# A change to a kernel

A Trainium2 kernel in raw Bass. Each change is traced through the code before it is run; then its result is given, and at the end why.

## The inputs

From the reference program:

~~~python
kernel_name = 'mk_hybrid_d1_jaxref_r8_7ec2b7'
~~~

The reference program's inputs, by name, type and shape:

~~~text
L0_attn_a_x: float32 [16, 512, 128]
L0_attn_a_W_qkv: float32 [384, 128]
L0_attn_a_b_qkv: float32 [384]
L0_attn_a_W_out: float32 [128, 128]
L0_attn_a_b_out: float32 [128]
L0_attn_a_W_gate: float32 [128, 128]
L0_attn_a_b_gate: float32 [128]
L0_attn_a_scale_gain: float32 [11, 16]
L0_attn_a_W_qscale: float32 [11, 8]
L0_attn_a_identity_bypass: float32 [16]
L0_attn_b_A: float32 [128, 128]
L0_attn_b_B: float32 [128, 128]
L0_attn_b_C: float32 [128, 128]
L0_attn_b_gamma: float32 [128]
L0_attn_b_beta: float32 [128]
L0_ffn_Wg: float32 [8, 128]
L0_ffn_W1: float32 [8, 128, 512]
L0_ffn_b1: float32 [8, 512]
L0_ffn_W2: float32 [8, 512, 128]
L0_ffn_b2: float32 [8, 128]
~~~

## The kernel

This version passes the check below. Parts that the changes do not touch are left out, as marked.

~~~python
from collections import namedtuple
from contextlib import ExitStack
import numpy as np
import concourse.bass as bass
from concourse import mybir
F32 = mybir.dt.float32
F32R = mybir.dt.float32r
I32 = mybir.dt.int32
ACT = mybir.ActivationFunctionType
ALU = mybir.AluOpType
X_AXIS = mybir.AxisListType.X
ds = bass.ds
P = 128
NB, NT, D, H, NS, NE, NH = 16, 512, 128, 16, 11, 8, 512
HD = D // H
TILES = NB * NT // P
TT = P // NB
CT = 32
CW = CT * NB
TPC = CW // P
CHUNKS = NT // CT
HC = NH // P
EPS = 1e-5
D4 = [0.4829629131445341, 0.8365163037378079, 0.2241438680420134, -0.1294095225512604]
PACK = 8
Job = namedtuple("Job", "units chunks tiles slots")
def job(first, second=()):
    units = [(0, c) for c in first] + [(1, c) for c in second]
    tiles = len(units) * TPC
    return Job(units, len(units), tiles, tiles + NE - 1)
JOB = [job(range(0, 4)), job(range(4, 7)), job(range(7, 10), range(0, 1)), job(range(10, 13), range(1, 2)),
       job(range(13, 15), range(2, 4)), job(range(15, 16), range(4, 6)), job((), range(6, 12)), job((), range(12, 16))]
JOBS = len(JOB)
CHUNKS_BEFORE = [sum(x.chunks for x in JOB[:n]) for n in range(JOBS + 1)]
TILES_BEFORE = [sum(x.tiles for x in JOB[:n]) for n in range(JOBS + 1)]
SLOTS_BEFORE = [sum(x.slots for x in JOB[:n]) for n in range(JOBS + 1)]
WORDS = [-(-x.slots // PACK) for x in JOB]
WORDS_BEFORE = [sum(WORDS[:n]) for n in range(JOBS + 1)]
PREPS, SLOTS = CHUNKS_BEFORE[JOBS], SLOTS_BEFORE[JOBS]
GT, ST = max(x.tiles for x in JOB), max(x.slots for x in JOB)
JOB_OF_PREP = [n for n, x in enumerate(JOB) for _ in range(x.chunks)]
JOB_OF_SLOT = [n for n, x in enumerate(JOB) for _ in range(x.slots)]
PASS_OF_PREP, CHUNK_OF_PREP = zip(*(u for x in JOB for u in x.units))
PREP_OF = {u: p for p, u in enumerate(u for x in JOB for u in x.units)}
W_RING, LATE_RING, X_RING, XN_RING = 3, 8, 4, 4
PE_PACE = 0.93
IDLE_US, FILL_US, FILL_SHARE, FREE_US = 0.5, 0.15, 0.65, 1.0
LATE_JOB = 6
LATE = CHUNKS_BEFORE[LATE_JOB]
SLOT_BANK = [4, 5, 2, 3]
WIDE_JOB = 4
WIDE = SLOTS_BEFORE[WIDE_JOB]
def place(s):
    if s < WIDE:
        return s % 2
    return [2, 3, WIDE % 2, 1 - WIDE % 2][(s - WIDE) % 4]
def parts(s):
    return HC if s >= WIDE else 2
def prior(s):
    return next((m for m in range(s - 1, max(s - 5, -1), -1) if place(m) == place(s)), -1)
def uses(s):
    return sum(1 for m in range(s + 1) if place(m) == place(s))
POW = [1 << m for m in range(9)]
TRI = [3 << m for m in range(8)]
PAD = CW
RING = 13
NPROD, NTERM = 7, 4
Shift = namedtuple("Shift", "g m steps")
def active(i):
    last = CT * (i + 1) - 1
    g0 = [m for m in range(8) if POW[m] <= last]
    g1 = [m for m in range(8) if TRI[m] <= last]
    return g0, g1, POW[8] <= last
def products(i):
    g0, g1, g2 = active(i)
    by_quadrant = [0, 2, 4, 6, 1, 3, 5, 7]
    out = [Shift(0, m, POW[m]) for m in by_quadrant if m in g0] + [Shift(1, m, TRI[m]) for m in by_quadrant if m in g1]
    return out + ([Shift(2, 0, POW[8])] if g2 else []) + [Shift(None, 0, 0)]
def terms(i):
    g0, g1, g2 = active(i)
    out = [Shift(None, 0, 0)] + [Shift(0, m, POW[m]) for m in g0] + [Shift(1, m, TRI[m]) for m in g1[::-1]]
    return out + ([Shift(2, 0, POW[8])] if g2 else [])
def batches(i):
    g0, g1, g2 = active(i)
    out, at = [], 0
    for ms in (g0, g1):
        for odd in range(2):
            n = len([m for m in ms if m % 2 == odd])
            out.append(range(at, at + n))
            at += n
    return [x for x in out if len(x)]
def batch_of(i, j):
    return next(b for b, x in enumerate(batches(i)) if j in x)
def last_batch(i, g):
    return max(b for b, x in enumerate(batches(i)) if products(i)[x[0]].g == g)
def farthest(shifts):
    return next(j for j, s in enumerate(shifts) if s.steps == TRI[7])
def halves(i, g):
    n = len(active(i)[g])
    return [min(4, n)] + ([n - 4] if n > 4 else [])
def last_term(i, g=None):
    return max(j for j, s in enumerate(terms(i)) if g is None or s.g == g)
def window(i, steps):
    at = CW * i - NB * steps
    return PAD + (at - RING * CW if at >= (RING - 1) * CW and i >= RING else at)
STATS_GROUP = [(0, 1), (1, 4), (4, 8), (8, 12), (12, 16)]
GROUP_OF = [r for r, (lo, hi) in enumerate(STATS_GROUP) for _ in range(lo, hi)]
LAST_READS = [("product", CHUNKS - 1, len(products(CHUNKS - 1)) - 1), ("term", CHUNKS - 1, last_term(CHUNKS - 1))]
def timeline():
    made, todo = {}, {}
    def piece(engine, what, n, k, us, rank, after, lands=0.15, bank0=None):
        us = us * PE_PACE if engine == "PE" else us
        todo[what, n, k] = [engine, us, rank, [x for x in after if x is not None], lands, bank0]
    def past(what, n, k=0):
        return (what, n, k) if n >= 0 else None
    URGENT, USUAL = 0.0, 1.0
    for i in range(CHUNKS):
        prods, sums = products(i), terms(i)
        n = len(prods)
        before = i - 1
# ... lines 121 to 154 left out
        for g in (1, 0, 2):
            if g < 2 or g2:
                free = [("low", before, 2 * g + h) for h in range(len(halves(before, g)))] if i and g < 2 else [] if g < 2 else \
                    [("spread", before, last_term(before, 2)) if i and active(before)[2] else None]
                piece("PE", "rows", i, g, 0.8, USUAL,
                      [("scale", i, 1) if g == 1 else ("wshift", i, TPC - 1 if g == 0 else TPC)] + free, bank0=1)
# ... lines 161 to 184 left out
        for j, s in enumerate(sums):
# ... lines 186 to 190 left out
            piece("DVE", "term", i, j, 0.7, USUAL,
                  [("spread", i, j), ("vcopy", i, 0), ("add", before, last_term(before)) if i else None,
                   ("xT", i + 1, 0) if j == 3 and i + 1 < CHUNKS else None,
                   ("add", i, max(1, j - NTERM)) if j >= NTERM else None])
            if j:
# ... lines 196 to 204 left out
    for p in range(PREPS):
# ... lines 206 to 211 left out
        for k in range(TPC):
            piece("ACT", "pnorm", p, k, 0.29, rank,
                  [("pmom", p, 0)] + ([("scatter", old, JOB[old].tiles - 1)] if old is not None else [])
                  + (LAST_READS if p >= LATE else []))
        piece("PE", "pT", p, 0, 0.65, rank, [("pnorm", p, TPC - 1), past("plog", p - 1)], bank0=1)
        piece("ACT", "pcopy", p, 0, 0.62, rank, [("pT", p, 0)], bank0=0)
        piece("PE", "plog", p, 0, 1.05, rank, [("pcopy", p, 0), past("slots", n - 1)], bank0=1)
        piece("DVE", "plg", p, 0, 0.2, rank, [("plog", p, 0)], bank0=0)
    for n, x in enumerate(JOB):
        rank = USUAL
        last = CHUNKS_BEFORE[n + 1] - 1
# ... lines 223 to 298 left out
    can, free = {e: {} for e in engines}, {e: 0.0 for e in engines}
# ... lines 300 to 320 left out
        e, (at, _, _, key) = best
# ... lines 322 to 341 left out
ORDER, PLACE, TURN, BEGIN, WORK = timeline()
def fillings():
    out, end = {}, 0.0
    reader = {b: None for b in (1, 2, 3, 4, 5, 6, 7)}
    for key in ORDER["PE"]:
# ... lines 347 to 354 left out
        if what == "turn":
            reader.pop(SLOT_BANK[place(n)])
        elif what == "result" and k == parts(n) - 1:
            reader[SLOT_BANK[place(n)]] = "yadd", n, 0
        elif what == "rT":
# ... lines 360 to 362 left out
        elif what == "qproj":
            reader[1] = "product", n, len(products(n)) - 1
        elif what == "reduce" and k == 0:
            reader.pop(2)
            reader.pop(3)
        elif what == "spread" and k >= last_term(n) - 1:
            reader[2 + k % 2] = "term", n, k
        end = BEGIN[key] + WORK[key][1]
    return out
FILL = fillings()
def nth(what, n, k=0):
    return PLACE[what, n, k] + 1
def taken_before(what, n, k=0):
    return TURN[what, n, k]
def in_turn(what, n, k=0):
    return TURN[what, n, k] + 1
C_ID, C_UP, C_SEL = 0, 128, 256
C_REV = C_SEL + 64
C_KT = C_REV + NE
C_SI = C_KT + GT
C_PW = C_SI + ST
C_KEPT = C_PW + ST
C_BLK = C_KEPT
C_HM = C_BLK + P
C_ESEL = C_HM + H
C_ALL = C_ESEL + 4 * P
# ... lines 389 to 404 left out
class Steps:
    def __init__(self, eng, sem):
        self.eng, self.sem, self.n = eng, sem, 0
    def done(self, ins):
        ins.then_inc(self.sem, 1)
        self.n += 1
        return self.n
    def wait(self, n=None):
        self.eng.wait_ge(self.sem, self.n if n is None else n)
def build(nc, a, consts, out):
    with ExitStack() as ctx:
        def sb(name, shape, dt=F32):
            return ctx.enter_context(nc.sbuf_tensor(name, shape, dt))
        def sem(name):
            return ctx.enter_context(nc.semaphore(name))
        xs = [nc.dram_tensor(f"sorted_x{f}", (ST * P, D), F32, kind="Internal").ap() for f in range(2)]
        ys = [nc.dram_tensor(f"sorted_y{f}", (ST * P, D), F32, kind="Internal").ap() for f in range(2)]
        X = sb("X", [P, TILES * D])
        K = sb("K", [P, PAD + RING * CW])
        V = sb("V", [P, PAD + RING * CW])
# ... lines 425 to 484 left out
        ntl, ctl, bas = sb("ntl", [P, NE]), sb("ctl", [P, NE]), sb("bas", [P, NE])
        slot_i = sb("slot_i", [P, TILES_BEFORE[JOBS]], I32)
        te_i = sb("te_i", [1, SLOTS], I32)
        te_p = sb("te_p", [1, WORDS_BEFORE[JOBS]], I32)
# ... lines 489 to 496 left out
        prow, orow = row[:, 0:H * NS], row[:, H * NS:H * NS + D]
        mqs = K[:, late:late + H * NS]
        zero = K[:, late + 2 * CW:late + 3 * CW]
        bank = [ctx.enter_context(nc.psum_tensor(f"bank{j}", [P, 512], F32)) for j in range(8)]
        names = """consts_in weights_in w2_in b2_in norm_in filled wT_psum mqs_ready m_psum softplus setup_done zeros_written
            dve_step act_step pool_step h0_zero bank0_filled bank0_taken
            x_stats x_moments xn_ready q_psum shifted exp_done sums_inverted gains_ready scaled w_shifted
            products_ready reduced packed high_ready low_ready spread_ready terms_ready terms_added gated resid
            p_stats p_moments p_xn chosen slots_ready tiles_ready
            x_turned x_turned_copy hidden_ready gelu_ready y_psum y_ready y_added
            r_stats r_moments r_xn r_xT_psum r_xT r_xb step_psum h_ready r_y r_sum r_stats2 r_moments2 r_xn2 r_out
            out_stored""".split()
        S = {n: sem(n) for n in names}
        x_in = [sem(f"x_in{j}") for j in range(4)]
        xs_in = [sem(f"xs_in{u}") for u in range(X_RING)]
        w1_in = [sem(f"w1_in{u}") for u in range(W_RING)]
        w1_late_in = [sem(f"w1_late_in{u}") for u in range(LATE_RING)]
        ys_out = [sem(f"ys_out{u}") for u in range(4)]
        scattered = [sem(f"scattered{u}") for u in range(2)]
        back_in = [sem(f"back_in{u}") for u in range(2)]
        ident = cst[:, C_ID:C_ID + P]
        sel = [cst[:, C_SEL + 32 * s:C_SEL + 32 * s + 32] for s in range(2)]
        def x_dram(t, g):
            return t.rearrange("b (g t) d -> g t b d", t=TT)[g]
        def chunk_x(c):
            return X[:, c * CW:(c + 1) * CW]
        def tile(buf, k):
            return buf[:, k * P:(k + 1) * P]
        def by_dim(t):
            return t.rearrange("p (c d) -> p c d", d=D)
        def packed_experts(eng, n):
            words = range(WORDS_BEFORE[n], WORDS_BEFORE[n + 1])
            return [eng.value_load(te_p[:, x:x + 1], min_val=0, max_val=NE ** PACK - 1) for x in words]
        def expert(words, n, s):
            x = s - SLOTS_BEFORE[n]
            return (words[x // PACK] >> (3 * (x % PACK))) & (NE - 1)
        def first_matrix(n):
            late = n - SLOTS_BEFORE[LATE_JOB]
            if late < 0:
                return w1b[n % W_RING][:], w1_in[n % W_RING], 16 * (n // W_RING + 1)
            u = late % LATE_RING
            return K[:, u * NH:(u + 1) * NH], w1_late_in[u], 16 * (late // LATE_RING + 1)
        def normalised(p):
            return xnj[p % XN_RING] if p < LATE else V[:, (p - LATE) * CW:(p - LATE + 1) * CW]
        def of_part(n, k):
            return range(k * HC // parts(n), (k + 1) * HC // parts(n))
        def held(eng, value, top):
            return eng.snap(eng.to_reg(value), min_val=0, max_val=top)
        def tiles_scattered(n):
            return 16 * sum(JOB[m].tiles for m in range(n % 2, n + 1, 2))
        def stores_of_place(n, u):
            return 16 * sum(1 for s in range(SLOTS_BEFORE[n + 1]) if place(s) == u)
        block = ctx.enter_context(nc.Block())
        @block.sync
        def _(sp):
            sp.dma_start(cst[:], consts[:, 0:C_KEPT]).then_inc(S["consts_in"], 16)
            sp.dma_start(bload, consts[:, C_BLK:C_ESEL]).then_inc(S["consts_in"], 16)
            sp.dma_start(eload, consts[:, C_ESEL:C_ALL]).then_inc(S["consts_in"], 16)
            for c in range(CHUNKS):
                if c >= 4:
                    sp.wait_ge(x_in[c % 4], 16 * TPC * (c // 4))
                for k in range(TPC):
                    g = c * TPC + k
                    sp.dma_start(X[:, g * D:(g + 1) * D], x_dram(a["x"], g)).then_inc(x_in[c % 4], 16)
            sp.wait_ge(S["filled"], 1)
            for f in range(2):
                v = xs[f].rearrange("(t p) d -> p t d", p=P)
                for t in range(0, ST, 4):
                    x = min(4, ST - t)
                    sp.dma_start(v[:, t:t + x, :], by_dim(zero[:, 0:x * D])).then_inc(S["zeros_written"], 16)
            sp.dma_start(w2[:].rearrange("p (e c d) -> p e c d", e=NE, c=HC),
                         a["W2"].rearrange("e (c p) d -> p e c d", p=P)).then_inc(S["w2_in"], 16)
            sp.dma_start(b2bc[:], a["b2"].rearrange("e d -> (e d)").partition_broadcast(P)).then_inc(S["b2_in"], 16)
            for what, n, k in ORDER["SP"]:
                if what == "loadw":
                    late = n - SLOTS_BEFORE[LATE_JOB]
                    ring = LATE_RING if late >= 0 else W_RING
                    sp.wait_ge(S["tiles_ready"], JOB_OF_SLOT[n] + 1)
                    if late == 0:
                        sp.wait_ge(S["products_ready"], nth("product", CHUNKS - 1, len(products(CHUNKS - 1)) - 1))
                    elif n >= W_RING and not 0 < late < LATE_RING:
                        sp.wait_ge(S["hidden_ready"], nth("hidden", n - ring, parts(n - ring) - 1))
                    e = sp.value_load(te_i[:, n:n + 1], min_val=0, max_val=NE - 1)
                    buf, landed, _ = first_matrix(n)
                    sp.dma_start(buf, a["W1"][ds(e, 1), :, :].rearrange("a d h -> (a d) h")).then_inc(landed, 16)
                elif what == "loadx":
                    j = JOB_OF_SLOT[n]
                    s = n - SLOTS_BEFORE[j]
                    sp.wait_ge(scattered[j % 2], tiles_scattered(j))
                    if n >= X_RING:
                        sp.wait_ge(S["x_turned"], nth("turn", n - X_RING))
                    sp.dma_start(xsb[n % X_RING][:], xs[j % 2][s * P:(s + 1) * P, :]).then_inc(xs_in[n % X_RING], 16)
                elif what == "store":
                    j = JOB_OF_SLOT[n]
                    s = n - SLOTS_BEFORE[j]
                    sp.wait_ge(S["y_ready"], nth("yadd", n))
                    if j >= 2:
                        sp.wait_ge(S["y_added"], nth("gadd", CHUNKS_BEFORE[j - 1] - 1))
                    sp.dma_start(ys[j % 2][s * P:(s + 1) * P, :], ysb[place(n)][:]).then_inc(ys_out[place(n)], 16)
                elif what == "outst":
                    g = n * TPC + k
                    sp.wait_ge(S["y_added"], nth("gadd", PREP_OF[1, n]))
                    sp.dma_start(x_dram(out, g), X[:, g * D:(g + 1) * D]).then_inc(S["out_stored"], 16)
            sp.wait_ge(S["out_stored"], 16 * TILES)
        @block.gpsimd
        def _(pool):
            step = Steps(pool, S["pool_step"])
            for k, x in enumerate((-0.5, 0.5, 1.0 / D, EPS)):
                last = nc.gpsimd.memset(nums[:, k:k + 1], x)
# ... lines 606 to 608 left out
                def op(dst, x, y, o):
                    return nc.gpsimd.tensor_tensor(dst, x, y, o)
# ... lines 611 to 630 left out
            for what, n, k in ORDER["POOL"]:
                if what == "xmom":
                    lo, hi = STATS_GROUP[n]
                    pool.wait_ge(S["x_stats"], nth("xstats", hi - 1))
                    moments(xraw[:, 0:(hi - lo) * TPC * 6], xrs[:, lo * TPC:hi * TPC], xnm[:, lo * TPC:hi * TPC],
                            (hi - lo) * TPC).then_inc(S["x_moments"], 1)
                elif what == "add":
                    pool.wait_ge(S["terms_ready"], nth("term", n, k))
                    if k > 1:
                        pool.wait_ge(S["terms_added"], nth("add", n, k - 1))
                    elif n:
                        pool.wait_ge(S["bank0_filled"], in_turn("out", n - 1))
                    nc.gpsimd.tensor_tensor(acc[:], acc[:] if k > 1 else term[0][:], term[k % NTERM][:],
                                            ALU.add).then_inc(S["terms_added"], 1)
                elif what == "gmul":
                    pool.wait_ge(S["sums_inverted"], nth("grecip", n))
                    g3 = gains.rearrange("p (ch s) -> p ch s", s=NS)
                    nc.gpsimd.tensor_tensor(g3, g3, gmax.unsqueeze(2).broadcast_to([P, TPC * H, NS]), ALU.mult).then_inc(
                        S["gains_ready"], 1)
                elif what == "pmom":
                    pool.wait_ge(S["p_stats"], nth("pstats", n))
                    if n >= 2:
                        pool.wait_ge(S["p_xn"], nth("pnorm", n - 2, TPC - 1))
                    moments(praw[n % 2][:], prs[n % 2][:], pnm[n % 2][:], TPC).then_inc(S["p_moments"], 1)
                elif what == "scatter":
                    if k == 0:
                        pool.wait_ge(S["slots_ready"], n + 1)
                        if n >= 2:
                            pool.wait_ge(S["x_turned"], nth("turn", SLOTS_BEFORE[n - 1] - 1))
                        else:
                            pool.wait_ge(S["zeros_written"], 16 * 2 * -(-ST // 4))
                    at = TILES_BEFORE[n] + k
                    nc.gpsimd.indirect_dma_start(
                        out=xs[n % 2][0:JOB[n].slots * P, :], out_offset=bass.IndirectOffsetOnAxis(ap=slot_i[:, at:at + 1], axis=0),
                        in_=tile(normalised(CHUNKS_BEFORE[n] + k // TPC), k % TPC), in_offset=None).then_inc(scattered[n % 2], 16)
                elif what == "gather":
                    p = CHUNKS_BEFORE[n] + k // TPC
                    if k == 0:
                        for u in range(4):
                            if stores_of_place(n, u):
                                pool.wait_ge(ys_out[u], stores_of_place(n, u))
                    if k % TPC == 0 and p >= 2:
                        pool.wait_ge(S["y_added"], nth("gadd", p - 2))
                    at = TILES_BEFORE[n] + k
                    nc.gpsimd.indirect_dma_start(
                        out=tile(back[p % 2], k % TPC), out_offset=None, in_=ys[n % 2][0:JOB[n].slots * P, :],
                        in_offset=bass.IndirectOffsetOnAxis(ap=slot_i[:, at:at + 1], axis=0)).then_inc(back_in[p % 2], 16)
                elif what == "rmom":
                    pool.wait_ge(S["r_stats"], nth("rstats", n))
                    if n >= 2:
                        pool.wait_ge(S["r_xn"], nth("rnorm", n - 2, TPC - 1))
                    moments(rraw[n % 2][:], rrs[n % 2][:], rnm[n % 2][:], TPC).then_inc(S["r_moments"], 1)
                elif what == "rmom2":
                    pool.wait_ge(S["r_stats2"], nth("rstats2", n))
                    if n >= 2:
                        pool.wait_ge(S["r_xn2"], nth("rnorm2", n - 2, TPC - 1))
                    moments(rraw2[n % 2][:], rrs2[n % 2][:], rnm2[n % 2][:], TPC).then_inc(S["r_moments2"], 1)
        @block.scalar
        def _(act):
            def load(dst, src):
                act.dma_start(dst, src).then_inc(S["weights_in"], 16)
            for j in range(3):
                load(wload[:, j * D:(j + 1) * D], a["W_qkv"][j * D:(j + 1) * D, :])
            for j, n in enumerate(["W_gate", "W_out", "A", "B", "C"]):
                load(wload[:, (3 + j) * D:(4 + j) * D], a[n])
            load(small[0:NE, 0:D], a["Wg"])
            load(small[0:32, P:2 * P], a["b1"].rearrange("e (c p) -> (e c) p", p=P))
            with nc.allow_non_contiguous_dma(reason="a few small vectors become columns"):
                load(qkvb[:, 0:3], a["b_qkv"].rearrange("(a p) -> p a", p=P))
                load(qkvb[:, 3:4], a["b_gate"].rearrange("(p a) -> p a", a=1))
                load(byp[:, 0:1], bass.AP(a["identity_bypass"].tensor, 0, [[1, H], [0, HD], [1, 1]]))
                load(srows.rearrange("s (h i) -> s h i", i=HD),
                     bass.AP(a["W_qscale"].tensor, 0, [[HD, NS], [0, H], [1, HD]]))
                load(prow.rearrange("a (h s) -> a h s", h=H), bass.AP(a["scale_gain"].tensor, 0, [[0, 1], [1, H], [H, NS]]))
            for j, n in enumerate(["gamma", "beta"]):
                act.dma_start(gbrow[:, j * D:(j + 1) * D], a[n].partition_broadcast(P)).then_inc(S["norm_in"], 16)
# ... lines 707 to 717 left out
            def normalise(dst, src, rs, nm, k):
                return nc.scalar.activation(tile(dst, k), tile(src, k), ACT.Identity, bias=nm, scale=rs)
            for what, n, k in ORDER["ACT"]:
                if what == "xnorm":
                    if k == 0:
# ... lines 723 to 725 left out
                        if n >= 2:
                            act.wait_ge(S["terms_added"], nth("add", n - 2, last_term(n - 2)))
                    at = n * TPC + k
                    normalise(xn, chunk_x(n), xrs[:, at:at + 1], xnm[:, at:at + 1], k).then_inc(S["xn_ready"], 1)
                elif what == "xcopy":
                    act.wait_ge(S["bank0_filled"], in_turn("xT", n))
# ... lines 732 to 734 left out
                elif what in ("kcopy", "vcopy"):
# ... lines 736 to 742 left out
                    if n == 8:
                        act.wait_ge(S["zeros_written"], 16 * 2 * -(-ST // 4))
                    at = PAD + (n % RING) * CW
                    last = nc.scalar.activation(buf[:, at:at + CW], bank[0][:], ACT.Identity, bias=qkvb[:, j:j + 1])
                    if n == RING - 1:
                        last = nc.scalar.activation(buf[:, 0:PAD], bank[0][:], ACT.Identity, bias=qkvb[:, j:j + 1])
# ... lines 749 to 761 left out
                elif what == "rcopy":
                    act.wait_ge(S["bank0_filled"], in_turn("rows", n, k))
                    if n and k < 2:
                        act.wait_ge(S["low_ready"], max(nth("low", n - 1, 2 * k + h) for h in range(len(halves(n - 1, k)))))
                    elif n and active(n - 1)[2]:
                        act.wait_ge(S["spread_ready"], nth("spread", n - 1, last_term(n - 1, 2)))
                    h = P if k < 2 else H
                    nc.scalar.activation(wt[k][0:h, :], bank[0][0:h, :], ACT.Copy).then_inc(S["bank0_taken"], 1)
                elif what == "high":
                    g, h = divmod(k, 2)
                    act.wait_ge(S["packed"], nth("pack", n, g))
                    if n:
                        act.wait_ge(S["spread_ready"], nth("spread", n - 1, last_term(n - 1, g)))
                    own = slice(64 * h, 64 * h + H * halves(n, g)[h])
                    nc.scalar.activation(spreads[g][h][own, :], wt[g][own, :], ACT.Copy).then_inc(S["high_ready"], 1)
                elif what == "tanh":
                    act.wait_ge(S["bank0_filled"], in_turn("gatep", n))
                    if n:
                        act.wait_ge(S["gated"], nth("gate", n - 1))
                    nc.scalar.activation(th[:], bank[0][:], ACT.Tanh, scale=0.5, bias=halfgb[:]).then_inc(S["bank0_taken"], 1)
                elif what == "pnorm":
                    if k == 0:
                        act.wait_ge(S["p_moments"], nth("pmom", n))
                        if n >= LATE:
                            act.wait_ge(S["terms_ready"], nth("term", CHUNKS - 1, last_term(CHUNKS - 1)))
                        elif n >= XN_RING:
                            j = JOB_OF_PREP[n - XN_RING]
                            act.wait_ge(scattered[j % 2], tiles_scattered(j))
                    u = n % 2
                    normalise(normalised(n), chunk_x(CHUNK_OF_PREP[n]), prs[u][:, k:k + 1], pnm[u][:, k:k + 1],
                              k).then_inc(S["p_xn"], 1)
                elif what == "pcopy":
                    act.wait_ge(S["bank0_filled"], in_turn("pT", n))
                    nc.scalar.activation(pxT[:], bank[0][:], ACT.Copy).then_inc(S["bank0_taken"], 1)
                elif what == "turned":
                    act.wait_ge(S["x_turned"], nth("turn", n))
                    if prior(n) >= 0:
                        act.wait_ge(S["hidden_ready"], nth("hidden", prior(n), parts(prior(n)) - 1))
                    nc.scalar.activation(xTb[place(n)][:], bank[SLOT_BANK[place(n)]][:, 0:P], ACT.Copy).then_inc(S["x_turned_copy"], 1)
                elif what == "gelu":
                    j, u = JOB_OF_SLOT[n], place(n)
                    if j not in words:
                        act.wait_ge(S["tiles_ready"], j + 1)
                        words[j] = packed_experts(act, j)
                    if k == 0:
                        bias[n] = held(act, expert(words[j], j, n) * HC, (NE - 1) * HC)
# ... lines 808 to 810 left out
                    for c in of_part(n, k):
                        last = nc.scalar.activation(tile(hT[u], c), tile(bank[SLOT_BANK[u]], c), ACT.Gelu,
                                                    bias=b1T[:, ds(bias[n] + c, 1)])
                    last.then_inc(S["gelu_ready"], 1)
# ... lines 815 to 826 left out
                elif what == "state":
                    act.wait_ge(S["step_psum"], nth("step", n, k))
                    if k == 0 and n >= 2:
                        act.wait_ge(S["r_y"], nth("ry", n - 2))
                    cs = slice(k * NB, (k + 1) * NB)
# ... lines 832 to 838 left out
        def _(pe):
            pe.wait_ge(S["consts_in"], 48)
            pe.wait_ge(S["weights_in"], 16 * 15)
            for j in range(8):
                nc.tensor.transpose(tile(bank[j // 4], j % 4), tile(wload, j), ident)
            nc.tensor.transpose(bank[2][:, 0:NE], small[0:NE, 0:D], ident[0:NE, 0:NE])
            nc.tensor.transpose(bank[2][:, 32:64], small[0:32, P:2 * P], ident[0:32, 0:32])
# ... lines 846 to 851 left out
            def columns(dst, src):
                for c in range(TPC):
                    last = nc.tensor.transpose(tile(dst, c), tile(src, c), ident)
                return last
            words, second = {}, {}
            for what, n, k in ORDER["PE"]:
                if (what, n, k) in FILL:
# ... lines 859 to 862 left out
                    for _ in range(times):
                        nc.tensor.matmul(bank[b][:, 0:256], tile(esel, 0), esel[:, 0:256], start=True, stop=True,
                                         skip_group_check=True)
                if (what, n, k) in TURN and taken_before(what, n, k):
                    pe.wait_ge(S["bank0_taken"], taken_before(what, n, k))
                if what == "xT":
                    pe.wait_ge(S["xn_ready"], nth("xnorm", n, TPC - 1))
                    columns(bank[0], xn).then_inc(S["bank0_filled"], 1)
                elif what in ("kproj", "vproj", "gatep"):
                    j = {"kproj": 1, "vproj": 2, "gatep": 3}[what]
                    pe.wait_ge(S["bank0_taken"], in_turn("xT", n))
                    nc.tensor.matmul(bank[0][:], tile(projT, j), xnT[:], start=True, stop=True).then_inc(S["bank0_filled"], 1)
                elif what == "qproj":
                    pe.wait_ge(S["bank0_taken"], in_turn("xT", n))
                    if n:
                        pe.wait_ge(S["products_ready"], nth("product", n - 1, len(products(n - 1)) - 1))
                    nc.tensor.matmul(bank[1][:], tile(projT, 0), xnT[:], start=True, stop=True).then_inc(S["q_psum"], 1)
                elif what == "logit":
                    pe.wait_ge(S["bank0_taken"], in_turn("xT", n))
                    for c in range(2):
                        dst = bank[0][:, c * H * NS:(c + 1) * H * NS]
                        nc.tensor.matmul(dst, tile(xnT, 2 * k + c), mlog[:], start=True, stop=False)
                        last = nc.tensor.matmul(dst, ones_r[0:96, :], prior_rows, start=False, stop=True)
                    last.then_inc(S["bank0_filled"], 1)
                elif what == "rows":
# ... lines 888 to 891 left out
                    for c in range(TPC):
                        if k < 2:
                            last = nc.tensor.transpose(tile(bank[0], c), tile(w01[k], c), ident)
                        else:
                            last = nc.tensor.transpose(bank[0][0:H, c * P:(c + 1) * P], w8[:, c * H:(c + 1) * H], ident)
                    last.then_inc(S["bank0_filled"], 1)
                elif what == "reduce":
                    batch = batches(n)[k]
                    pe.wait_ge(S["products_ready"], nth("product", n, batch[-1]))
                    if k == 0 and n:
                        pe.wait_ge(S["terms_ready"], nth("term", n - 1, last_term(n - 1)))
                    for j in batch:
                        s = products(n)[j]
                        q, odd = divmod(s.m, 2)
                        last = nc.tensor.matmul(bank[2 + s.g][32 * q:32 * q + 32, :], sel[odd], prod[j % NPROD],
                                                start=(odd == 0), stop=(odd == 1 or s.m + 1 not in active(n)[s.g]))
# ... lines 908 to 913 left out
                elif what == "spread":
# ... lines 915 to 929 left out
                    else:
                        if s.m in (0, 4) or s.g == 1:
                            pe.wait_ge(S["low_ready"], nth("low", n, 2 * s.g + s.m // 4))
                        nc.tensor.matmul(dst[:], tile(esel, s.m % 4), spreads[s.g][s.m // 4][:], start=True,
                                         stop=True).then_inc(S["spread_ready"], 1)
                elif what == "out":
                    pe.wait_ge(S["gated"], nth("gate", n))
                    for c in range(TPC):
                        nc.tensor.matmul(tile(bank[0], c), tile(acc, c), outT[:], start=True, stop=False)
                        last = nc.tensor.matmul(tile(bank[0], c), ones_r[0:96, :], out_rows, start=False, stop=True)
                    last.then_inc(S["bank0_filled"], 1)
                elif what == "pT":
                    pe.wait_ge(S["p_xn"], nth("pnorm", n, TPC - 1))
                    columns(bank[0], normalised(n)).then_inc(S["bank0_filled"], 1)
                elif what == "plog":
                    pe.wait_ge(S["bank0_taken"], in_turn("pT", n))
# ... lines 946 to 1021 left out
        def _(dve):
            V_ = nc.vector
            step = Steps(dve, S["dve_step"])
            def statistics(src, raw, ready):
                for c in range(TPC):
                    last = V_.bn_stats(raw[:, 6 * c:6 * c + 6], tile(src, c))
                last.then_inc(ready, 1)
            def by_expert(t):
                return t.rearrange("p (g e) -> p g e", e=NE)
# ... lines 1031 to 1080 left out
            for what, n, k in ORDER["DVE"]:
# ... lines 1082 to 1114 left out
                elif what == "product":
# ... lines 1116 to 1124 left out
                    if k >= NPROD:
                        dve.wait_ge(S["reduced"], nth("reduce", n, batch_of(n, k - NPROD)))
                    at = window(n, products(n)[k].steps)
                    V_.scalar_tensor_tensor(out=prod[k % NPROD], in0=bank[1][:], scalar=qkvb[:, 0:1], in1=K[:, at:at + CW],
                                            op0=ALU.add, op1=ALU.mult).then_inc(S["products_ready"], 1)
                elif what == "pack":
# ... lines 1131 to 1138 left out
                elif what == "low":
                    g, h = divmod(k, 2)
                    x = H * halves(n, g)[h]
                    own, other = slice(64 * h, 64 * h + x), slice(64 - 64 * h, 64 - 64 * h + x)
# ... lines 1143 to 1145 left out
                elif what == "term":
                    dve.wait_ge(S["spread_ready"], nth("spread", n, k))
                    if k == 0:
                        dve.wait_ge(S["bank0_taken"], in_turn("vproj", n))
                        if n:
                            dve.wait_ge(S["terms_added"], nth("add", n - 1, last_term(n - 1)))
                    if k == 3 and n + 1 < CHUNKS:
                        dve.wait_ge(S["bank0_filled"], in_turn("xT", n + 1))
                    if k >= NTERM:
                        dve.wait_ge(S["terms_added"], nth("add", n, max(1, k - NTERM)))
                    at = window(n, terms(n)[k].steps)
                    V_.tensor_tensor(term[k % NTERM][:], bank[2 + k % 2][:], V[:, at:at + CW], ALU.mult).then_inc(
                        S["terms_ready"], 1)
                elif what == "gate":
# ... lines 1160 to 1175 left out
                elif what == "plg":
                    q = n - CHUNKS_BEFORE[JOB_OF_PREP[n]]
                    dve.wait_ge(S["bank0_filled"], in_turn("plog", n))
                    x = TPC * NE
                    V_.tensor_copy(lg[:, q * x:(q + 1) * x], bank[0][:, 0:x]).then_inc(S["bank0_taken"], 1)
                elif what == "choose":
                    g, x = JOB[n].tiles, JOB[n].tiles * NE
                    full = [P, g, NE]
                    lg_, tmp_, m_ = by_expert(lg[:, 0:x]), by_expert(tmp[:, 0:x]), m64[:, 0:g]
                    rev = cst[:, C_REV:C_REV + NE].unsqueeze(1).broadcast_to(full)
                    dve.wait_ge(S["bank0_taken"], in_turn("plog", CHUNKS_BEFORE[n + 1] - 1))
                    step.done(V_.tensor_reduce(m_, lg_, X_AXIS, ALU.max))
                    step.wait()
# ... lines 1189 to 1196 left out
                elif what == "ccopy":
                    x = JOB[n].tiles * NE
                    dve.wait_ge(S["bank0_filled"], in_turn("counts", n))
                    V_.tensor_copy(cnt[:, 0:2 * x], bank[0][:, 0:2 * x]).then_inc(S["bank0_taken"], 1)
                elif what == "ranks":
                    g, x = JOB[n].tiles, JOB[n].tiles * NE
                    dve.wait_ge(S["bank0_taken"], in_turn("counts", n))
                    tot = by_expert(cnt[:, x:2 * x])
# ... lines 1205 to 1217 left out
                elif what == "slots":
                    g, x = JOB[n].tiles, JOB[n].tiles * NE
                    full = [P, g, NE]
                    tmp_ = by_expert(tmp[:, 0:x])
# ... lines 1222 to 1233 left out
                    step.wait()
                    V_.tensor_copy(slot_i[:, TILES_BEFORE[n]:TILES_BEFORE[n + 1]], slotf[:, 0:g]).then_inc(S["slots_ready"], 1)
                elif what == "texp":
                    x, words_n = JOB[n].slots, WORDS[n]
                    t3v, dims = t3[:, 0:x * (NE - 1)].rearrange("p (s e) -> p s e", e=NE - 1), [1, x, NE - 1]
                    step.wait(summed["ranks", n])
# ... lines 1240 to 1248 left out
                        last = V_.tensor_reduce(word[:, v:v + 1], t3[:, v * PACK:min(x, (v + 1) * PACK)], X_AXIS, ALU.add)
                    step.done(last)
                    step.wait()
                    V_.tensor_copy(te_p[:, WORDS_BEFORE[n]:WORDS_BEFORE[n + 1]], word[:, 0:words_n]).then_inc(
                        S["tiles_ready"], 1)
                elif what == "yadd":
                    j, u = JOB_OF_SLOT[n], place(n)
                    if j not in words:
                        dve.wait_ge(S["b2_in"], 16)
                        dve.wait_ge(S["tiles_ready"], j + 1)
                        words[j] = packed_experts(dve, j)
                    e = held(dve, expert(words[j], j, n) * D, (NE - 1) * D)
                    dve.wait_ge(S["y_psum"], nth("result", n, parts(n) - 1))
                    if uses(n) > 1:
                        dve.wait_ge(ys_out[u], 16 * (uses(n) - 1))
                    V_.tensor_tensor(ysb[u][:], bank[SLOT_BANK[u]][:, 0:D], b2bc[:, ds(e, D)], ALU.add).then_inc(S["y_ready"], 1)
                elif what == "gadd":
                    x = chunk_x(CHUNK_OF_PREP[n])
                    dve.wait_ge(back_in[n % 2], 16 * TPC * (n // 2 + 1))
                    V_.tensor_tensor(x, x, back[n % 2][:], ALU.add).then_inc(S["y_added"], 1)
                elif what == "rstats":
                    dve.wait_ge(S["y_added"], nth("gadd", PREP_OF[0, n]))
                    if n >= 2:
                        dve.wait_ge(S["r_moments"], nth("rmom", n - 2))
                    statistics(chunk_x(n), rraw[n % 2], S["r_stats"])
                elif what == "rres":
                    u = n % 2
                    dve.wait_ge(S["r_y"], nth("ry", n))
                    V_.tensor_tensor(rxn[u][:], rxn[u][:], bank[6 + u][:], ALU.add).then_inc(S["r_sum"], 1)
                elif what == "rstats2":
                    dve.wait_ge(S["r_sum"], nth("rres", n))
                    if n >= 2:
                        dve.wait_ge(S["r_moments2"], nth("rmom2", n - 2))
                    statistics(rxn[n % 2], rraw2[n % 2], S["r_stats2"])
                elif what in ("rgam", "rbeta"):
                    r3, j = by_dim(rxn[n % 2][:]), int(what == "rbeta")
                    if what == "rgam":
                        dve.wait_ge(S["r_xn2"], nth("rnorm2", n, TPC - 1))
                    else:
                        step.wait(summed["rgam", n])
                    scale = tile(gbrow, j).unsqueeze(1).broadcast_to([P, TPC, D])
                    summed[what, n] = step.done(V_.tensor_tensor(r3, r3, scale, ALU.add if j else ALU.mult))
                elif what == "rout":
                    step.wait(summed["rbeta", n])
                    V_.tensor_tensor(chunk_x(n), chunk_x(n), rxn[n % 2][:], ALU.add).then_inc(S["r_out"], 1)
_ARGS = {
# ... lines 1295 to 1301 left out
def kernel(**inputs):
# ... lines 1303 to 1306 left out
    for short, name in _ARGS.items():
        arr = np.ascontiguousarray(inputs[name])
        arrays[f"in_{short}"] = arr
        args[short] = nc.dram_tensor(f"in_{short}", arr.shape, mybir.dt.from_np(arr.dtype), kind="ExternalInput").ap()
    arrays["in_consts"] = constants()
    consts = nc.dram_tensor("in_consts", (P, C_ALL), F32, kind="ExternalInput").ap()
    out = nc.dram_tensor("out_x", (NB, NT, D), F32, kind="ExternalOutput").ap()
# ... lines 1314 to 1317 left out
~~~

## The check

Each version is built for the chip and then run in the instruction-level simulator with its race detector on. The run must end, and the outputs must be finite and agree with the reference within bounds. A version can fail by a data race, a semaphore race, a deadlock, NaN or inf, wrong values, a read of memory that it has not written, or a refusal by the build. The simulator fills memory that was never written with NaN and refuses most reads of bytes that still belong to an earlier tile.

## Change 1, to the kernel above

~~~diff
--- before.py
+++ after.py
@@ -60,6 +60,8 @@
     return next((m for m in range(s - 1, max(s - 5, -1), -1) if place(m) == place(s)), -1)
 def uses(s):
     return sum(1 for m in range(s + 1) if place(m) == place(s))
+UNDER_WAY = 3
+LIMIT_SCATTER, LIMIT_GATHER = 4, 3
 POW = [1 << m for m in range(9)]
 TRI = [3 << m for m in range(8)]
 PAD = CW
@@ -512,8 +514,8 @@
         w1_in = [sem(f"w1_in{u}") for u in range(W_RING)]
         w1_late_in = [sem(f"w1_late_in{u}") for u in range(LATE_RING)]
         ys_out = [sem(f"ys_out{u}") for u in range(4)]
-        scattered = [sem(f"scattered{u}") for u in range(2)]
-        back_in = [sem(f"back_in{u}") for u in range(2)]
+        scattered = [[sem(f"scattered{u}{q}") for q in range(TPC)] for u in range(2)]
+        back_in = [[sem(f"back_in{u}{q}") for q in range(TPC)] for u in range(2)]
         ident = cst[:, C_ID:C_ID + P]
         sel = [cst[:, C_SEL + 32 * s:C_SEL + 32 * s + 32] for s in range(2)]
         def x_dram(t, g):
@@ -543,7 +545,7 @@
         def held(eng, value, top):
             return eng.snap(eng.to_reg(value), min_val=0, max_val=top)
         def tiles_scattered(n):
-            return 16 * sum(JOB[m].tiles for m in range(n % 2, n + 1, 2))
+            return 16 * sum(JOB[m].chunks for m in range(n % 2, n + 1, 2))
         def stores_of_place(n, u):
             return 16 * sum(1 for s in range(SLOTS_BEFORE[n + 1]) if place(s) == u)
         block = ctx.enter_context(nc.Block())
@@ -582,7 +584,8 @@
                 elif what == "loadx":
                     j = JOB_OF_SLOT[n]
                     s = n - SLOTS_BEFORE[j]
-                    sp.wait_ge(scattered[j % 2], tiles_scattered(j))
+                    for q in range(TPC if s == 0 else 0):
+                        sp.wait_ge(scattered[j % 2][q], tiles_scattered(j))
                     if n >= X_RING:
                         sp.wait_ge(S["x_turned"], nth("turn", n - X_RING))
                     sp.dma_start(xsb[n % X_RING][:], xs[j % 2][s * P:(s + 1) * P, :]).then_inc(xs_in[n % X_RING], 16)
@@ -659,10 +662,14 @@
                             pool.wait_ge(S["x_turned"], nth("turn", SLOTS_BEFORE[n - 1] - 1))
                         else:
                             pool.wait_ge(S["zeros_written"], 16 * 2 * -(-ST // 4))
+                    if n >= LIMIT_SCATTER and k >= UNDER_WAY:
+                        c, q = divmod(k - UNDER_WAY, TPC)
+                        pool.wait_ge(scattered[n % 2][q], tiles_scattered(n) - 16 * (JOB[n].chunks - c - 1))
                     at = TILES_BEFORE[n] + k
                     nc.gpsimd.indirect_dma_start(
                         out=xs[n % 2][0:JOB[n].slots * P, :], out_offset=bass.IndirectOffsetOnAxis(ap=slot_i[:, at:at + 1], axis=0),
-                        in_=tile(normalised(CHUNKS_BEFORE[n] + k // TPC), k % TPC), in_offset=None).then_inc(scattered[n % 2], 16)
+                        in_=tile(normalised(CHUNKS_BEFORE[n] + k // TPC), k % TPC), in_offset=None).then_inc(
+                            scattered[n % 2][k % TPC], 16)
                 elif what == "gather":
                     p = CHUNKS_BEFORE[n] + k // TPC
                     if k == 0:
@@ -671,10 +678,15 @@
                                 pool.wait_ge(ys_out[u], stores_of_place(n, u))
                     if k % TPC == 0 and p >= 2:
                         pool.wait_ge(S["y_added"], nth("gadd", p - 2))
+                    if n >= LIMIT_GATHER and k >= UNDER_WAY:
+                        c, q = divmod(k - UNDER_WAY, TPC)
+                        c += CHUNKS_BEFORE[n]
+                        pool.wait_ge(back_in[c % 2][q], 16 * (c // 2 + 1))
                     at = TILES_BEFORE[n] + k
                     nc.gpsimd.indirect_dma_start(
                         out=tile(back[p % 2], k % TPC), out_offset=None, in_=ys[n % 2][0:JOB[n].slots * P, :],
-                        in_offset=bass.IndirectOffsetOnAxis(ap=slot_i[:, at:at + 1], axis=0)).then_inc(back_in[p % 2], 16)
+                        in_offset=bass.IndirectOffsetOnAxis(ap=slot_i[:, at:at + 1], axis=0)).then_inc(
+                            back_in[p % 2][k % TPC], 16)
                 elif what == "rmom":
                     pool.wait_ge(S["r_stats"], nth("rstats", n))
                     if n >= 2:
@@ -786,7 +798,8 @@
                             act.wait_ge(S["terms_ready"], nth("term", CHUNKS - 1, last_term(CHUNKS - 1)))
                         elif n >= XN_RING:
                             j = JOB_OF_PREP[n - XN_RING]
-                            act.wait_ge(scattered[j % 2], tiles_scattered(j))
+                            for q in range(TPC):
+                                act.wait_ge(scattered[j % 2][q], tiles_scattered(j))
                     u = n % 2
                     normalise(normalised(n), chunk_x(CHUNK_OF_PREP[n]), prs[u][:, k:k + 1], pnm[u][:, k:k + 1],
                               k).then_inc(S["p_xn"], 1)
@@ -1264,7 +1277,8 @@
                     V_.tensor_tensor(ysb[u][:], bank[SLOT_BANK[u]][:, 0:D], b2bc[:, ds(e, D)], ALU.add).then_inc(S["y_ready"], 1)
                 elif what == "gadd":
                     x = chunk_x(CHUNK_OF_PREP[n])
-                    dve.wait_ge(back_in[n % 2], 16 * TPC * (n // 2 + 1))
+                    for q in range(TPC):
+                        dve.wait_ge(back_in[n % 2][q], 16 * (n // 2 + 1))
                     V_.tensor_tensor(x, x, back[n % 2][:], ALU.add).then_inc(S["y_added"], 1)
                 elif what == "rstats":
                     dve.wait_ge(S["y_added"], nth("gadd", PREP_OF[0, n]))
~~~

### Trace

1. Hunks in diff order.
 - Constants: `UNDER_WAY = 3`, `LIMIT_SCATTER, LIMIT_GATHER = 4, 3`.
 - Semaphores: `scattered` and `back_in` go from 2 entries each to 2 lists of `TPC`.
 - `tiles_scattered(n)` sums `chunks` instead of `tiles`.
 - `loadx` (SP): waits on four semaphores, only when `s == 0`.
 - `scatter` (GpSimd): a new wait on tile k-3 for jobs 4 and up; the increment goes to `[k % TPC]`.
 - `gather` (GpSimd): a new wait on tile k-3 for jobs 3 and up; the increment goes to `back_in[p % 2][k % TPC]`.
 - `pnorm` (ACT) and `gadd` (DVE): each waits on four semaphores.
 No buffer, bank, shape or access pattern changes.

2. Constants worked out. CW = 32*16 = 512, so TPC = 4. Chunks per job are 4, 3, 4, 4, 4, 3, 6, 4, which sum to 32 = PREPS. `CHUNKS_BEFORE` is 0, 4, 7, 11, 15, 19, 22, 28, 32. Job tiles are 4 times the chunks, so `k % TPC` gives each of the four semaphores exactly `chunks` scatters per job.

3. Semaphore budget. The name list holds 66. `x_in` 4, `xs_in` 4, `w1_in` 3, `w1_late_in` 8 and `ys_out` 4 bring it to 89; 8 + 8 new ones give 105. The Trainium skill gives 256 per NeuronCore. What the block or builder adds is unseen, but the change adds only 12.

4. Is `tiles_scattered` right under the new division? Even jobs: 16*4 = 64 for job 0, 128 for job 2, 192 for job 4, 288 for job 6. Odd jobs: 48, 112, 160, 224. Each q of a parity receives 16 per chunk, so after job 4 each of `scattered[0][0..3]` stands at 16*(4+4+4) = 192. The totals agree. All printed callers (`loadx`, `pnorm`, the new scatter wait) index a q.

5. Does the new scatter wait name the right tile? `c, q = divmod(k - UNDER_WAY, TPC)`, threshold `tiles_scattered(n) - 16 * (JOB[n].chunks - c - 1)`.
 - Job 4, k=3: c=0, q=0, 192 - 48 = 144 = 128 + 16. Tile 0 is the first of job 4 on q=0, after 128 from jobs 0 and 2.
 - Job 4, k=7: c=1, q=0, 192 - 32 = 160; tile 4 is the second on q=0.
 - Job 4, k=15: tile 12, c=3, q=0, 192.
 - Job 6, k=23: tile 20, c=5, q=0, 288.
 Each threshold equals what has been issued on that q so far: tile k+1, the next with that q, comes later on the same queue. The wait is reachable and not early.

6. Can different increments meet one of these waits, as with two DMAs in flight on one semaphore? The Trainium skill warns that engine completions of a later DMA can fill the count for an earlier one. In job 4, tile k-4 has the same q as tile k; it was awaited before tile k-1 was issued, so only one DMA per q is under way. In jobs 0 to 3 there is no limit: job 0 can have four in flight on `scattered[0][0]`. The only threshold used there is the total 64, which needs all four complete.

7. Could a job's scatters overlap the preceding same-parity job's on the same semaphore? At k == 0 with n >= 2 the pool waits `x_turned` for the last slot of job n-2. That turn needs the loaded slot, and SP issued that load after waiting all four q of job n-2. So the 128 underneath job 4's 144 has fully landed. The intermediate wait is unambiguous.

8. Does dropping the wait for `s > 0` in `loadx` leave reads of `xs` unordered with the scatter? SP executes its waits in its own stream, so the four waits at the job's first slot cover every later load, provided slot 0 of a job comes first in `ORDER["SP"]`. The lines that build that order are left out. The printed ring use agrees with ascending n: `xsb[n % X_RING]`, and the wait on turn n-4. Job 5's loads lie after job 4's first slot and use `xs[1]` with their own wait.

9. Gather wait: tile k-3 lies in prep `c = CHUNKS_BEFORE[n] + (k-3)//4`, threshold `16 * (c // 2 + 1)`. Job 3, k=3: c=11, `back_in[1][0]` >= 96; odd preps 1,3,5,7,9,11 are six, 6*16 = 96. k=4 (p=12): c=11, q=1, `back_in[1][1]` >= 96. Job 7, k=15: tile 12, c=31, q=0, 256; sixteen odd preps give 256. Correct also across jobs whose first chunk is odd, since c is the global prep number and the increment uses the global p.

10. Two gathers in flight on one `back_in` entry? Entry [p%2][q] is used by p and then by p+2. At `k % TPC == 0` the pool waits `gadd` of p-2, and that `gadd` waited all four q. So at most one DMA is under way per entry, also in jobs 0 to 2. The new DVE wait, for n=5, is 48 on each of `back_in[1][0..3]`: preps 1, 3 and 5. It covers all four tiles before `V_.tensor_tensor(x, x, back[n % 2][:], ALU.add)` reads them.

11. Does the pool waiting for its own DMAs make a cycle? The awaited DMA was issued three tiles earlier on the same queue, and DMA engines themselves wait on no semaphore, by the Trainium skill. Its completion asks nothing more of the pool's later items. This needs tiles of a job to be issued in ascending k. The ordering lines are left out, but the k == 0 and `k % TPC == 0` guards lean on that same order. Other pool work between is merely delayed.

12. `pnorm` recycling of `xnj`: prep 4 waits job 0's 64 on four q; prep 11 waits job 2 (n-4 = 7), 128 on each. Never its own job below LATE = 22, since jobs 0 to 5 have at most four chunks. Later overshoot by job j+2 only raises the count. ACT cannot be waiting for scatters that depend on it.

13. Names: the new `q` and `c` are assigned before use in each branch; `p` in gather is not overwritten; `plg` sets its own `q`. Any use of `scattered` or `back_in` in left-out lines cannot be seen, and none is indicated.

14. Weighing. No fault was found. The riskiest new access is the intermediate scatter wait, with several DMAs sharing a count; the per-q split closes it together with `pool.wait_ge(S["x_turned"], nth("turn", SLOTS_BEFORE[n - 1] - 1))`. The residual doubt is the unseen order lists. The forecast is a pass.

Verdict before the run: it passes the check (chance of passing: 90 in 100).

### Result

The version passed the check. It also gave the right result on a Trainium2 chip.

## Why change 1 passed

A near version failed with a semaphore race:

~~~text
SemaphoreRace: Pool (I-6080) waits for semaphore $189 scattered0 >= 528, which can be met by Pool (I-6065) (incremented it to 528) and also by Pool (I-6074) (incremented it to 560): on hardware the wait may pass after either.
~~~

From that version to this one (the hunks that bear on the fault; 3 others are left out):

~~~diff
--- before.py
+++ after.py
@@ -515,6 +515,6 @@
         w1_late_in = [sem(f"w1_late_in{u}") for u in range(LATE_RING)]
         ys_out = [sem(f"ys_out{u}") for u in range(4)]
-        scattered = [sem(f"scattered{u}") for u in range(2)]
-        back_in = [sem(f"back_in{u}") for u in range(2)]
+        scattered = [[sem(f"scattered{u}{q}") for q in range(TPC)] for u in range(2)]
+        back_in = [[sem(f"back_in{u}{q}") for q in range(TPC)] for u in range(2)]
         ident = cst[:, C_ID:C_ID + P]
         sel = [cst[:, C_SEL + 32 * s:C_SEL + 32 * s + 32] for s in range(2)]
@@ -546,5 +546,5 @@
             return eng.snap(eng.to_reg(value), min_val=0, max_val=top)
         def tiles_scattered(n):
-            return 16 * sum(JOB[m].tiles for m in range(n % 2, n + 1, 2))
+            return 16 * sum(JOB[m].chunks for m in range(n % 2, n + 1, 2))
         def stores_of_place(n, u):
             return 16 * sum(1 for s in range(SLOTS_BEFORE[n + 1]) if place(s) == u)
@@ -663,9 +664,11 @@
                             pool.wait_ge(S["zeros_written"], 16 * 2 * -(-ST // 4))
                     if n >= LIMIT_SCATTER and k >= UNDER_WAY:
-                        pool.wait_ge(scattered[n % 2], tiles_scattered(n) - 16 * (JOB[n].tiles - (k - UNDER_WAY) - 1))
+                        c, q = divmod(k - UNDER_WAY, TPC)
+                        pool.wait_ge(scattered[n % 2][q], tiles_scattered(n) - 16 * (JOB[n].chunks - c - 1))
                     at = TILES_BEFORE[n] + k
                     nc.gpsimd.indirect_dma_start(
                         out=xs[n % 2][0:JOB[n].slots * P, :], out_offset=bass.IndirectOffsetOnAxis(ap=slot_i[:, at:at + 1], axis=0),
-                        in_=tile(normalised(CHUNKS_BEFORE[n] + k // TPC), k % TPC), in_offset=None).then_inc(scattered[n % 2], 16)
+                        in_=tile(normalised(CHUNKS_BEFORE[n] + k // TPC), k % TPC), in_offset=None).then_inc(
+                            scattered[n % 2][k % TPC], 16)
                 elif what == "gather":
                     p = CHUNKS_BEFORE[n] + k // TPC
@@ -677,11 +680,12 @@
                         pool.wait_ge(S["y_added"], nth("gadd", p - 2))
                     if n >= LIMIT_GATHER and k >= UNDER_WAY:
-                        r, q = divmod(k - UNDER_WAY, TPC)
-                        r += CHUNKS_BEFORE[n]
-                        pool.wait_ge(back_in[r % 2], 16 * (TPC * (r // 2) + q + 1))
+                        c, q = divmod(k - UNDER_WAY, TPC)
+                        c += CHUNKS_BEFORE[n]
+                        pool.wait_ge(back_in[c % 2][q], 16 * (c // 2 + 1))
                     at = TILES_BEFORE[n] + k
                     nc.gpsimd.indirect_dma_start(
                         out=tile(back[p % 2], k % TPC), out_offset=None, in_=ys[n % 2][0:JOB[n].slots * P, :],
-                        in_offset=bass.IndirectOffsetOnAxis(ap=slot_i[:, at:at + 1], axis=0)).then_inc(back_in[p % 2], 16)
+                        in_offset=bass.IndirectOffsetOnAxis(ap=slot_i[:, at:at + 1], axis=0)).then_inc(
+                            back_in[p % 2][k % TPC], 16)
                 elif what == "rmom":
                     pool.wait_ge(S["r_stats"], nth("rstats", n))
~~~

The place most likely to break is the new mid-job scatter wait, issued while later scatters are still under way. In the near version the parity shared one `scattered[n % 2]`. Jobs 0 and 2 leave it at 16 * 32 = 512. Job 4's tiles 0, 1 and 2 then bring it to 528, 544 and 560, and the k = 3 wait asks for 528. The message says that this can be met by the increment to 528 and also by the one to 560; these are likely tiles 0 and 2.

The deciding rule stands in the message, and in the Trainium skill's DMA page: a count short of the total, shared by DMAs in flight, does not say which of them landed.

Here `.then_inc(scattered[n % 2][k % TPC], 16)` gives tiles k-3, k-2 and k-1 separate semaphores. The next tile with tile k-3's q is k+1, issued after this wait, so 144 on `scattered[0][0]` names tile 0 only. The preceding same-parity job is closed off by the `x_turned` wait at k == 0.

The gather limit has the same split. The near version's `back_in[r % 2]` wait had the same shape (336 for job 3's tile 0, with later gathers able to fill it). No message names it: not run separately.

The trace in hindsight. Steps 6 and 7 decided it. Step 6 finds that one DMA per q is under way in the limited jobs and that unlimited jobs are awaited only by their total; step 7 shows that the earlier job has landed. Steps 9 and 10 do the same for gathers.

Recounted: 105 semaphores, 144, 160, 192 and 288 for scatters, 96 and 256 for gathers, 48 for `gadd` of n = 5.

Steps 8 and 11 rested on the left-out order lists, as they said; step 7 also on the unprinted `turn` code, and step 13 on unseen uses. The result settles those doubts for the checker: slot 0's waits cover the later loads, and the pool's wait on its own DMAs does not hang. The chip run gave the right result too.

To carry over. When a change adds a wait for one particular DMA while later DMAs on the same semaphore may be in flight, check that each increment of that semaphore which the wait does not count is ordered after the wait or after the increments that it counts; a wait for the total of everything that can be issued before it does not have this problem.
